# A change to a kernel

A Trainium2 kernel in Tile. Each change is traced through the code before it is run; then its result is given, and at the end why.

## The reference

~~~python
import numpy as np
import jax
import jax.numpy as jnp
def _softmax(x, axis=-1):
    return jax.nn.softmax(x, axis=axis)
def _gelu(x):
    return jax.nn.gelu(x, approximate=True)
def _silu(x):
    return jax.nn.silu(x)
def _sigmoid(x):
    return jax.nn.sigmoid(x)
def _layernorm(x, axis=-1, eps=1e-5):
    m = jnp.mean(x, axis=axis, keepdims=True)
    v = jnp.var(x, axis=axis, keepdims=True)
    return (x - m) / jnp.sqrt(v + eps)
def _scatter_add(tgt, idx, src, axis=0):
    return tgt.at[idx].add(src)
def _segment_sum(src, seg, n):
    return jax.ops.segment_sum(src, seg, n)
kernel_name = 'mk_adj_preln_d1_adj_256_f98fdc'
def setup_inputs(seed: int = 0):
    np.random.seed(seed)
    _w = jnp.asarray
    def _rec_inputs():
        import jax
        import jax.numpy as jnp
        _gk = jax.random.key(seed)
        x = -0.0005207 + 1.001 * jax.random.normal(jax.random.fold_in(_gk, 1), (3327, 256), jnp.float32)
        _a = jax.random.bernoulli(jax.random.fold_in(_gk, 2), 0.00120228, (3327, 3327))
        _a = jnp.logical_or(_a, jnp.eye(3327, dtype=bool))
        _af = _a.astype(jnp.float32)
        _af = _af * jax.random.uniform(jax.random.fold_in(_gk, 3), (3327, 3327), jnp.float32, 0.05, 1)
        adj = _af
        return x, adj
    x, adj = _rec_inputs()
    def _L0_gnn_setup():
        import jax, jax.numpy as jnp
        import numpy as np
        D_IN = 256
        D_ATTN = 64
        STEPS = 2
        TOP_P = 0.9
        TAU = 1.0
        LN_EPS = 1e-05
        N_NODES = 8192
        def _top_p_attention(X, W1, W2, W3):
            q = X @ W1.T @ W2.T
            k = X @ W3.T
            logits = q @ k.T / TAU
            probs = jax.nn.softmax(logits, axis=-1)
            idx = jnp.argsort(-probs, axis=-1)
            sp = jnp.take_along_axis(probs, idx, axis=-1)
            cs = jnp.cumsum(sp, axis=-1)
            keep_sorted = cs - sp < TOP_P
            rows = jnp.arange(probs.shape[0])[:, None]
            mask = jnp.zeros(probs.shape, dtype=bool).at[rows, idx].set(keep_sorted)
            A = probs * mask
            return A / jnp.maximum(A.sum(-1, keepdims=True), 1e-12)
        key = jax.random.key(seed)
        ks = jax.random.split(key, 8)
        N, d, da, steps = (N_NODES, D_IN, D_ATTN, STEPS)
        X = jax.random.normal(ks[0], (N, d), dtype=jnp.float32)
        S = jax.random.uniform(ks[1], (N, N), dtype=jnp.float32)
        W1 = jax.random.normal(ks[2], (da, d), dtype=jnp.float32) / np.sqrt(d)
        W2 = jax.random.normal(ks[3], (da, da), dtype=jnp.float32) / np.sqrt(da)
        W3 = jax.random.normal(ks[4], (da, d), dtype=jnp.float32) / np.sqrt(d)
        U1 = jax.random.normal(ks[5], (steps, d, d), dtype=jnp.float32) / np.sqrt(d)
        U2 = jax.random.normal(ks[6], (steps, d, d), dtype=jnp.float32) / np.sqrt(d)
        ln_g = jnp.ones((d,), dtype=jnp.float32)
        ln_b = jnp.zeros((d,), dtype=jnp.float32)
        return {'X': X, 'S': S, 'W1': W1, 'W2': W2, 'W3': W3, 'U1': U1, 'U2': U2, 'ln_g': ln_g, 'ln_b': ln_b}
    _L0_gnn_all = _L0_gnn_setup()
    _L0_gnn_in = {k: v for k, v in _L0_gnn_all.items() if k in ('W1', 'W2', 'W3', 'U1', 'U2', 'ln_g', 'ln_b', )}
    del _L0_gnn_all
    return {
        "x": x,
        "adj": adj,
        "L0_gnn_W1": _L0_gnn_in["W1"],
        "L0_gnn_W2": _L0_gnn_in["W2"],
        "L0_gnn_W3": _L0_gnn_in["W3"],
        "L0_gnn_U1": _L0_gnn_in["U1"],
        "L0_gnn_U2": _L0_gnn_in["U2"],
        "L0_gnn_ln_g": _L0_gnn_in["ln_g"],
        "L0_gnn_ln_b": _L0_gnn_in["ln_b"],
    }
def reference(x, adj, L0_gnn_W1, L0_gnn_W2, L0_gnn_W3, L0_gnn_U1, L0_gnn_U2, L0_gnn_ln_g, L0_gnn_ln_b):
    import jax
    import jax.numpy as jnp
    def _L0_gnn_ref(X, S, W1, W2, W3, U1, U2, ln_g, ln_b):
        import jax, jax.numpy as jnp
        import numpy as np
        D_IN = 256
        D_ATTN = 64
        STEPS = 2
        TOP_P = 0.9
        TAU = 1.0
        LN_EPS = 1e-05
        N_NODES = 8192
        def _top_p_attention(X, W1, W2, W3):
            q = X @ W1.T @ W2.T
            k = X @ W3.T
            logits = q @ k.T / TAU
            probs = jax.nn.softmax(logits, axis=-1)
            idx = jnp.argsort(-probs, axis=-1)
            sp = jnp.take_along_axis(probs, idx, axis=-1)
            cs = jnp.cumsum(sp, axis=-1)
            keep_sorted = cs - sp < TOP_P
            rows = jnp.arange(probs.shape[0])[:, None]
            mask = jnp.zeros(probs.shape, dtype=bool).at[rows, idx].set(keep_sorted)
            A = probs * mask
            return A / jnp.maximum(A.sum(-1, keepdims=True), 1e-12)
        N = X.shape[0]
        R = S + jnp.eye(N, dtype=X.dtype)
        R = R / R.sum(-1, keepdims=True)
        Z = jnp.zeros_like(X)
        Xf = X
        Xa = X
        for n in range(STEPS):
            A = _top_p_attention(Xa, W1, W2, W3)
            Xf = R @ Xf
            Xa = A @ Xa
            Z = Z + Xf @ U1[n].T + Xa @ U2[n].T
        h = X + Z
        mu = h.mean(-1, keepdims=True)
        var = jnp.mean((h - mu) ** 2, axis=-1, keepdims=True)
        return (h - mu) / jnp.sqrt(var + LN_EPS) * ln_g + ln_b
    h = jnp.maximum(_layernorm(x, axis=-1), 0.0)
    x = x + _L0_gnn_ref(h, adj, L0_gnn_W1, L0_gnn_W2, L0_gnn_W3, L0_gnn_U1, L0_gnn_U2, L0_gnn_ln_g, L0_gnn_ln_b)
    return x
~~~

## The kernel

This version passes the check below. Parts that the changes do not touch are left out, as marked.

~~~python
import math
from contextlib import ExitStack
import concourse.bass as bass
import concourse.tile as tile
from concourse import mybir
from concourse.masks import make_identity
from concourse._compat import with_exitstack
F32 = mybir.dt.float32
I32 = mybir.dt.int32
I16 = mybir.dt.int16
U8 = mybir.dt.uint8
AF = mybir.ActivationFunctionType
ALU = mybir.AluOpType
AX = mybir.AxisListType
PSUM = bass.MemoryType.PSUM
P = 128
N = 3327
D = 256
DA = 64
NT = (N + P - 1) // P
NP = NT * P
ND = D // P
TOP_P = 0.9
LN_EPS = 1e-5
SCALE = 1.9
BITS = 27
FIRST = 2.0 ** -7
# ... lines 28 to 42 left out
):
    nc = tc.nc
    const = ctx.enter_context(tc.tile_pool(name="const", bufs=1))
    nodes = ctx.enter_context(tc.tile_pool(name="nodes", bufs=1))
    epool = ctx.enter_context(tc.tile_pool(name="e", bufs=4))
    scan = ctx.enter_context(tc.tile_pool(name="scan", bufs=1))
    adjp = ctx.enter_context(tc.tile_pool(name="adjp", bufs=2))
    tpool = ctx.enter_context(tc.tile_pool(name="tpool", bufs=2))
    row = ctx.enter_context(tc.tile_pool(name="row", bufs=2))
    small = ctx.enter_context(tc.tile_pool(name="small", bufs=4))
    ps_l = ctx.enter_context(tc.tile_pool(name="ps_l", bufs=2, space=PSUM))
    ps_t = ctx.enter_context(tc.tile_pool(name="ps_t", bufs=2, space=PSUM))
    ps_a = ctx.enter_context(tc.tile_pool(name="ps_a", bufs=1, space=PSUM))
    ps_r = ctx.enter_context(tc.tile_pool(name="ps_r", bufs=1, space=PSUM))
    ps_m = ctx.enter_context(tc.tile_pool(name="ps_m", bufs=2, space=PSUM))
    x0 = nodes.tile([P, NT, D + 1], F32, tag="x0", name="x0")
    xf1 = nodes.tile([P, NT, D], F32, tag="xf1", name="xf1")
    xa1 = nodes.tile([P, NT, D + 1], F32, tag="xa1", name="xa1")
    kT = nodes.tile([DA, NP], F32, tag="kT", name="kT")
    rrs = nodes.tile([P, NT], F32, tag="rrs", name="rrs")
# ... lines 63 to 67 left out
    ident = const.tile([P, P], F32, tag="ident", name="ident")
    make_identity(nc, ident)
    w1 = const.tile([P, ND, DA], F32, tag="w1", name="w1")
    w3 = const.tile([P, ND, DA], F32, tag="w3", name="w3")
    w2 = const.tile([DA, DA], F32, tag="w2", name="w2")
# ... lines 73 to 75 left out
    u1 = const.tile([P, 2, ND, D], F32, tag="u1", name="u1")
    u2 = const.tile([P, 2, ND, D], F32, tag="u2", name="u2")
    gam = const.tile([P, D], F32, tag="gam", name="gam")
    bet = const.tile([P, D], F32, tag="bet", name="bet")
# ... lines 80 to 86 left out
    mhalf = const.tile([P, 1], F32, tag="mhalf", name="mhalf")
    nc.gpsimd.memset(mhalf, -0.5)
    def mean_rstd(rows):
        st = small.tile([P, 6], F32, tag="bn", name="st")
        mv = small.tile([P, 2], F32, tag="mv", name="mv")
        rstd = small.tile([P, 1], F32, tag="rstd", name="rstd")
        nc.vector.bn_stats(st, rows)
        nc.vector.bn_aggr(mv, st)
        nc.gpsimd.tensor_scalar(rstd, mv[:, 1:2], LN_EPS, None, ALU.add)
        nc.gpsimd.tensor_tensor(rstd, rstd, mhalf, ALU.pow)
        return mv[:, 0:1], rstd
    def transposed(rows):
        pt = ps_t.tile([P, 4, P], F32, tag="pt", name="pt")
        for c in range(ND):
            nc.tensor.transpose(pt[:, c, :], rows[:, c * P : (c + 1) * P], ident)
        xT = row.tile([P, ND, P], F32, tag="xT", name="xT", bufs=4)
        nc.scalar.copy(xT, pt[:, :ND, :])
        return xT
    def weights(xa, t, z):
        xT = transposed(xa[:, t, :D])
        pq = ps_m.tile([P, D], F32, tag="pm", name="pq")
        for c in range(ND):
            nc.tensor.matmul(pq[:DA, :P], w1[:, c, :], xT[:, c, :], start=c == 0, stop=c == ND - 1)
        q1 = row.tile([DA, P], F32, tag="q1", name="q1")
        nc.scalar.copy(q1, pq[:DA, :P])
        pq2 = ps_m.tile([P, D], F32, tag="pm", name="pq2")
        nc.tensor.matmul(pq2[:DA, :P], w2, q1, start=True, stop=True)
        qT = row.tile([DA, P], F32, tag="qT", name="qT")
        nc.scalar.copy(qT, pq2[:DA, :P])
        e = epool.tile([P, NP], F32, tag="e", name="e")
        for j in range(0, NP, 512):
            w = min(512, NP - j)
            pl = ps_l.tile([P, 512], F32, tag="pl", name="pl")
            nc.tensor.matmul(pl[:, :w], qT, kT[:, j : j + w], start=True, stop=True)
            nc.scalar.copy(e[:, j : j + w], pl[:, :w])
        bias = small.tile([P, 1], F32, tag="bias", name="bias")
# ... lines 123 to 127 left out
    def nucleus(es, z):
        n = len(es)
        thr = small.tile([P, 2], F32, tag="thr", name="thr")
        cand = small.tile([P, 2], F32, tag="cand", name="cand")
        ncand = small.tile([P, 2], F32, tag="ncand", name="ncand")
        over = small.tile([P, 2], F32, tag="over", name="over")
        cnt = small.tile([P, 2], F32, tag="cnt", name="cnt")
        mass = small.tile([P, 2], F32, tag="mass", name="mass")
        low = small.tile([P, 2], I32, tag="low", name="low")
# ... lines 137 to 139 left out
        for k in range(BITS - 1, -1, -1):
            nc.vector.tensor_scalar(ncand, cand, -1.0, None, ALU.mult)
            for a in range(n):
                ja = scan.tile([P, NP], U8, tag="ja", name="ja")
                nc.scalar.activation(ja, es[a], AF.Relu, bias=ncand[:, a : a + 1],
                                     accum_out=over[:, a : a + 1])
                jv = scan.tile([P, NP], U8, tag="jv", name="jv")
# ... lines 147 to 154 left out
        rc = small.tile([P, 2], F32, tag="rc", name="rc")
        nc.vector.reciprocal(rc, cand)
        nc.vector.tensor_scalar(ncand, cand, -1.0, None, ALU.mult)
        lim = small.tile([P, 2], F32, tag="lim", name="lim")
        for a in range(n):
# ... lines 160 to 163 left out
            eq = scan.tile([P, NP], U8, tag="jv", name="eq")
            nc.vector.tensor_scalar(eq, e, cand[:, c], None, ALU.is_equal)
            nth = scan.tile([P, NP], I16, tag="nth", name="nth")
# ... lines 167 to 173 left out
    def attend(e, xa, dst):
        pa = ps_a.tile([P, D + 1], F32, tag="pa", name="pa")
        for j0 in range(0, NT, 4):
            w = min(4, NT - j0)
            pt = ps_t.tile([P, 4, P], F32, tag="pt", name="pt")
            for j in range(w):
                nc.tensor.transpose(pt[:, j, :], e[:, (j0 + j) * P : (j0 + j + 1) * P], ident)
            eT = tpool.tile([P, 4, P], F32, tag="eT", name="eT", bufs=3)
# ... lines 182 to 185 left out
        ra = small.tile([P, 1], F32, tag="ra", name="ra")
        nc.vector.reciprocal(ra, pa[:, D : D + 1])
        nc.scalar.mul(dst, pa[:, :D], ra)
    def diffuse(xf, t, w, dst):
        pr = ps_r.tile([P, D + 1], F32, tag="pr", name="pr")
        half = NT // 2
        for h in range(2):
            at = adjp.tile([P, half, P], F32, tag="at", name="at")
# ... lines 194 to 198 left out
        if w > D:
            rs = small.tile([P, 1], F32, tag="rs", name="rs")
# ... lines 201 to 208 left out
    def finish(t, xf2, xa2):
# ... lines 210 to 215 left out
        pz = ps_m.tile([P, D], F32, tag="pm", name="pz")
# ... lines 217 to 220 left out
        y = row.tile([P, D], F32, tag="y", name="y")
        nc.vector.tensor_tensor(y, pz, x0[:, t, :D], ALU.add)
        xr = row.tile([P, D], F32, tag="xr", name="xr")
# ... lines 224 to 232 left out
    for step in range(2):
        xa = (x0, xa1)[step]
        xf = (x0, xf1)[step]
        for t in range(NT):
            xT = transposed(xa[:, t, :D])
            pk = ps_m.tile([P, D], F32, tag="pm", name="pk")
# ... lines 239 to 242 left out
        def start(g):
            z = small.tile([P, 2], F32, tag="z", name="z")
            return z, [weights(xa, t, z[:, i : i + 1]) for i, t in enumerate(groups[g])]
        ready = start(0)
        for g, ts in enumerate(groups):
# ... lines 248 to 251 left out
            for t in ts:
                if step == 0:
                    diffuse(xf, t, D + 1, xf1[:, t, :])
                else:
                    xf2s.append(row.tile([P, D], F32, tag="xf2", name="xf2"))
                    diffuse(xf, t, D, xf2s[-1])
            nucleus(es, z)
            for i, t in enumerate(ts):
                if step == 0:
                    attend(es[i], xa, xa1[:, t, :D])
                else:
                    xa2 = row.tile([P, D], F32, tag="xa2", name="xa2")
# ... lines 264 to 266 left out
BIG = 1.0e30
SEG = 168
NSEG = -(-NP // SEG)
ROUNDS = (5, 6)
PG = (0.72168716, 3.51308980, -3.48705157)
PK = (3.57528079, -2.54929187, 0.86603878)
OFFSET = (18.0, 14.0)
TOPK = 8 * max(ROUNDS)
LNY = 0.25 * math.log(0.72)
SQG, SQK = ((c[0], c[1] / (2 * c[0]), c[2] - c[1] ** 2 / (4 * c[0])) for c in (PG, PK))
HALF = NT // 2
PARTS = -(-NT // 4)
AHEAD = (2, 2)
COUNTED = [t for t in range(NT - 2) if t % 2 == 0]
MADE = 13
HALVES = 9
FIRST = 8 * P
CUT = 4
AD = 4
DIRECT = 4
LIST = 16
KT = DIRECT + 2
IN_ORDER = mybir.DependencyInfo(mybir.DependencyClass.NoSync, mybir.DependencyReason.DATA)
NONE = NP - 1
@with_exitstack
def guess_graph_layer(ctx, tc, x, adj, w1t, w2t, w3t, u1t, u2t, ln_g, ln_b, out, flag):
    nc = tc.nc
    const = ctx.enter_context(tc.tile_pool(name="const", bufs=1))
    nodes = ctx.enter_context(tc.tile_pool(name="nodes", bufs=1))
    scan = ctx.enter_context(tc.tile_pool(name="scan", bufs=1))
    adjp = ctx.enter_context(tc.tile_pool(name="adjp", bufs=3))
    tpool = ctx.enter_context(tc.tile_pool(name="tpool", bufs=3))
    row = ctx.enter_context(tc.tile_pool(name="row", bufs=1))
    dram = ctx.enter_context(tc.tile_pool(name="dram", bufs=1, space=bass.MemoryType.DRAM))
    small = ctx.enter_context(tc.tile_pool(name="small", bufs=4))
    ps_l = ctx.enter_context(tc.tile_pool(name="ps_l", bufs=2, space=PSUM))
    ps_t = ctx.enter_context(tc.tile_pool(name="ps_t", bufs=2, space=PSUM))
    ps_a = ctx.enter_context(tc.tile_pool(name="ps_a", bufs=1, space=PSUM))
    ps_r = ctx.enter_context(tc.tile_pool(name="ps_r", bufs=1, space=PSUM))
    V, G, S, PE = nc.vector, nc.gpsimd, nc.scalar, nc.tensor
    rows_of = lambda t: min(P, N - t * P)
    valid = lambda t: 0 <= t < NT
    S.preload_act_table_set("natural_log_exp_and_others")
    x0 = nodes.tile([P, NT, D], F32, tag="x0", name="x0")
    xw = nodes.tile([P, NT, D], F32, tag="xw", name="xw")
    both = nodes.tile([P, 2, HALF, P], F32, tag="both", name="both")
    after = nodes.tile([P, HALF, P], F32, tag="after", name="after")
# ... lines 314 to 317 left out
    es = [nodes.tile([P, NP], F32, tag=f"e{k}", name=f"e{k}") for k in range(4)]
    es += [x0.rearrange("p t d -> p (t d)")[:, k * NP : (k + 1) * NP] for k in range(2)]
    rrs = nodes.tile([P, NT], F32, tag="rrs", name="rrs")
# ... lines 321 to 324 left out
    ident = const.tile([P, P], F32, tag="ident", name="ident")
    make_identity(nc, ident)
    wk = const.tile([P, ND, 3 * DA], F32, tag="wk", name="wk")
# ... lines 328 to 331 left out
    w2d = const.tile([P, P], F32, tag="w2d", name="w2d")
    for h in range(2):
        for c in range(2):
            nc.sync.dma_start(w2d[h * DA : (h + 1) * DA, c * DA : (c + 1) * DA], w2t)
    u1 = const.tile([P, ND, 2, D], F32, tag="u1", name="u1")
    u2 = const.tile([P, ND, 2, D], F32, tag="u2", name="u2")
    gam = const.tile([P, D], F32, tag="gam", name="gam")
    bet = const.tile([P, D], F32, tag="bet", name="bet")
    uh = es[3][:, : 4 * (2 * D + 1)].rearrange("p (n d) -> p n d", n=4)
    G.memset(uh[:, :, 2 * D :], 1.0)
    for e in (es[0], es[1], es[3]):
        G.memset(e[:, N:NP], 0.0)
    half = const.tile([P, 4], F32, tag="half", name="half")
    for k, c in enumerate((-0.5, 0.5, -1.0, -0.5)):
        G.memset(half[:, k : k + 1], c)
    law = const.tile([P, 7, NT], F32, tag="law", name="law")
    one = const.tile([P, 8], F32, tag="one", name="one")
    for k, c in enumerate((1.0, -1.0, 5.0e-4, SQG[1], SQK[1], math.log(10.0), LNY, 1.0e-12)):
        G.memset(one[:, k : k + 1], c)
    of_s = const.tile([P, 4], F32, tag="of_s", name="of_s")
    for k, c in enumerate((SQG[0], SQG[2], -SQK[0], -SQK[2])):
        G.memset(of_s[:, k : k + 1], c)
    ones = const.tile([P, 1], F32, tag="ones", name="ones")
    G.memset(ones, 1.0)
    fl = const.tile([P, 1], F32, tag="fl", name="fl")
    G.memset(fl, 0.0)
    gsum = const.tile([DA, DA + 1], F32, tag="gsum", name="gsum")
    G.memset(gsum, 0.0)
    krs = const.tile([P, 2, DA + 1], F32, tag="krs", name="krs")
    G.memset(krs[:, :, DA : DA + 1], 1.0)
    upto = const.tile([P, P], F32, tag="upto", name="upto")
    G.memset(upto, 1.0)
    G.affine_select(upto, upto, pattern=[[1, P]], compare_op=ALU.is_gt, fill=0.0, base=0,
                    channel_multiplier=-1)
    place = const.tile([P, P], F32, tag="place", name="place")
    G.iota(place, pattern=[[1, P]], base=0, channel_multiplier=0, allow_small_or_imprecise_dtypes=True)
    part = const.tile([P, 1], F32, tag="part", name="part")
    G.iota(part, pattern=[[1, 1]], base=0, channel_multiplier=1, allow_small_or_imprecise_dtypes=True)
    back = const.tile([P, NT], F32, tag="back", name="back")
    G.iota(back, pattern=[[-1, NT]], base=NONE, channel_multiplier=-NT, allow_small_or_imprecise_dtypes=True)
    lists = const.tile([P, NT, LIST + 1], F32, tag="lists", name="lists")
    over = const.tile([P, NT], F32, tag="over", name="over")
    index = const.tile([P, NT, DIRECT + 1], I32, tag="index", name="index")
    ax = dram.tile([NT, P, D], F32, tag="ax", name="ax")
    bx = dram.tile([P, NT, D + 1], F32, tag="bx", name="bx")
    vx = dram.tile([P, NT, D], F32, tag="vx", name="vx")
    sx = dram.tile([NT, P, D], F32, tag="sx", name="sx")
    cx = dram.tile([NT, P, KT * P], F32, tag="cx", name="cx")
    qm = const.tile([P, 2, 2 * DA + 2], F32, tag="qm", name="qm")
    rec = const.tile([P, 2, 4, NT], F32, tag="rec", name="rec")
    bb = const.tile([P, TOPK + 1], F32, tag="bb", name="bb")
    G.memset(bb[:, 0:1], 0.0)
    w2x = const.tile([P, P], F32, tag="w2x", name="w2x")
    def spread_of(rows):
        st = small.tile([P, 6], F32, tag="bn", name="st")
        mv = small.tile([P, 2], F32, tag="mv", name="mv")
        V.bn_stats(st, rows)
        V.bn_aggr(mv, st)
        return mv
    def inverse(mv):
        rstd = small.tile([P, 1], F32, tag="rstd", name="rstd")
        G.tensor_scalar(rstd, mv[:, 1:2], LN_EPS, None, ALU.add)
        G.tensor_tensor(rstd, rstd, half[:, :1], ALU.pow)
        return rstd
    def transposed(rows, pt=None, xT=None):
        if pt is None:
            pt = ps_t.tile([P, 4, P], F32, tag="pt", name="pt")
        for c in range(ND):
            PE.transpose(pt[:, c, :], rows[:, c * P : (c + 1) * P], ident)
        if xT is None:
            xT = tpool.tile([P, ND, P], F32, tag="xT", name="xT", bufs=2)
        S.copy(xT, pt[:, :ND, :])
        return xT
    def prep(xT, t):
        j, h = divmod(t, 2)
        pk = ps_t.tile([P, 4, P], F32, tag="pt", name="pk")
# ... lines 408 to 421 left out
        pg = ps_t.tile([P, 4, P], F32, tag="pt", name="pg")
        PE.matmul(pg[:DA, 0, : DA + 1], kr[:, :DA], kr, start=True, stop=True)
        gt = small.tile([DA, DA + 1], F32, tag="gt", name="gt", bufs=2)
        S.copy(gt, pg[:DA, 0, : DA + 1])
        G.tensor_tensor(gsum, gsum, gt, ALU.add)
    def moments(step, gram):
        gs = small.tile([DA, DA + 1], F32, tag="gs", name="gs", bufs=1)
        n = sum(rows_of(t) for t in COUNTED)
        V.tensor_scalar(gs, gram, 1.0 / n, None, ALU.mult)
        pq = ps_t.tile([P, 4, P], F32, tag="pt", name="pq")
        PE.matmul(pq[:, 0, : DA + 1], w2x[:DA, :], gs, start=True, stop=True)
        V.tensor_copy(qm[:, step, :DA], w2d[:, :DA])
        V.tensor_copy(qm[:, step, DA : DA + 1], pq[:, 0, DA : DA + 1])
        V.tensor_copy(qm[:, step, DA + 1 : 2 * DA + 1], pq[:, 0, :DA])
        V.tensor_scalar(qm[:, step, 2 * DA + 1 :], pq[:, 0, DA : DA + 1], -1.0, None, ALU.mult)
    def project(step, t, queries=True, law=True):
        qp = query_at(t)
        pq = ps_t.tile([P, 4, P], F32, tag="pt", name="pq")
# ... lines 440 to 445 left out
        if queries:
            qT = tpool.tile([P, P], F32, tag="qT", name="qT", bufs=3)
# ... lines 448 to 450 left out
        mq = small.tile([P, 2 * DA + 2], F32, tag="mq", name="mq", bufs=2)
        S.copy(mq, pm)
        yield
        ms = small.tile([P, 9], F32, tag="ms", name="ms")
# ... lines 455 to 464 left out
    def laws(ts):
        at = lambda k, a, b: law[:, k, a:b]
        few_of = [ts[h::2][n : n + 3] for n in range(0, len(ts), 3) for h in range(2)]
        for few in filter(len, few_of):
            pq = ps_t.tile([P, 4, P], F32, tag="pt", name="pq")
            pm = pq.rearrange("p a b -> p (a b)")[:, : 3 * (2 * DA + 2)].rearrange("p (t n) -> p t n", t=3)
            for k, t in enumerate(few):
                PE.matmul(pm[:, k, :], query_of(t), qm[query_at(t), 1, :], start=True, stop=True)
            wide = scan.tile([P, NP], F32, tag="w", name="wide")
            mq = wide[:, : 3 * (2 * DA + 2)].rearrange("p (t n) -> p t n", t=3)
            V.tensor_copy(mq[:, : len(few)], pm[:, : len(few)])
            V.tensor_copy(law[:, 2, few[0] : few[-1] + 1 : 2], mq[:, : len(few), DA])
            for k, t in enumerate(few):
                V.scalar_tensor_tensor(mq[:, k, : DA + 1], mq[:, k, : DA + 1], 1.0, mq[:, k, DA + 1 :],
                                       ALU.mult, ALU.mult, accum_out=at(1, t, t + 1))
            yield
        a, b = ts[0], ts[-1] + 1
        s, var, m = (at(k, a, b) for k in range(3))
        S.activation(s, var, AF.Ln, bias=con(7))
        S.activation(s, s, AF.Exp, scale=0.5)
        for k, c in ((3, SQG[0]), (4, SQG[2]), (5, -SQK[0]), (6, -SQK[2])):
            G.tensor_scalar(at(k, a, b), s, c, 1.0e-4, ALU.mult, ALU.add)
        G.tensor_tensor(at(4, a, b), at(4, a, b), var, ALU.add)
        G.tensor_tensor(at(4, a, b), at(4, a, b), m, ALU.add)
        G.tensor_scalar(m, m, 0.25, LNY - 0.25 * math.log(0.1 / N), ALU.mult, ALU.add)
        G.tensor_scalar(var, var, 0.125, None, ALU.mult)
        G.tensor_tensor(var, var, m, ALU.add)
    def law_of(t):
        return lambda k: law[:, {7: 1, 8: 4}.get(k, k), t : t + 1]
    def weights(step, t, live, known=True):
# ... lines 495 to 501 left out
        r["za"] = za = small.tile([P, CUT + 1], F32, tag="za", name="za")
# ... lines 503 to 505 left out
        for n in range(CUT):
            c = n * wd
            pl = ps_l.tile([P, 2, 512], F32, tag="pl", name="pl")
# ... lines 509 to 521 left out
    def guessed(r, g):
        r["col"] = col = lambda k: g[:, k : k + 1]
        ms = r["ms"]
        S.activation(r["za"], r["za"], AF.Copy, accum_out=r["Z"])
        S.activation(col(0), r["Z"], AF.Ln)
        S.activation(col(2), col(0), AF.Relu, scale=-0.25, bias=ms(7))
        S.activation(col(2), col(2), AF.Exp, scale=-1.0, bias=con(6))
        S.activation(col(3), col(2), AF.Square, bias=con(3))
        S.activation(col(9), col(3), AF.Exp, scale=ms(3), bias=ms(8))
        return col
    def con(k):
        return one[:, k : k + 1]
    def through(e, f, guess, sign, total):
        ja = scan.tile([P, NP], U8, tag="ja", name="ja")
        S.activation(ja, e, f, bias=guess, scale=sign, accum_out=total)
    def measured_once(r):
        e, ms = r["e"], r["ms"]
        col = guessed(r, small.tile([P, 17], F32, tag="g", name="g"))
        S.activation(col(4), col(2), AF.Square, bias=con(4))
        S.activation(col(11), col(4), AF.Identity, scale=ms(5), bias=ms(6))
        S.activation(col(1), col(0), AF.Exp, scale=-1.0, bias=con(5))
# ... lines 543 to 547 left out
        oa = small.tile([P, 3], F32, tag="oa", name="oa")
# ... lines 549 to 554 left out
        S.activation(col(6), col(4), AF.Ln, scale=col(1), bias=con(2))
        S.activation(col(3), col(4), AF.Square, scale=col(1), bias=con(1))
        S.activation(col(3), col(3), AF.Ln, scale=0.5, bias=col(10))
        S.activation(col(3), col(3), AF.Identity, scale=-1.0, bias=col(6))
        S.activation(col(3), col(3), AF.Exp, scale=col(11))
# ... lines 560 to 565 left out
    def measured_twice(r):
        e, ms = r["e"], r["ms"]
        col = guessed(r, small.tile([P, 18], F32, tag="g", name="g"))
        S.activation(col(1), col(0), AF.Exp, scale=-1.0, bias=con(5))
        S.activation(col(11), col(2), AF.Square, bias=con(4))
# ... lines 571 to 573 left out
        oa = small.tile([P, 3], F32, tag="oa", name="oa")
# ... lines 575 to 580 left out
        S.activation(col(6), col(4), AF.Ln, scale=col(1), bias=con(2))
        S.activation(col(6), col(6), AF.Exp, scale=col(11))
        S.activation(col(13), col(6), AF.Copy, scale=col(9))
# ... lines 584 to 594 left out
        S.activation(col(2), d1, AF.Abs, scale=col(1), bias=con(1))
        S.activation(col(2), col(2), AF.Ln, scale=0.2, bias=col(10))
        S.activation(col(3), d1, AF.Ln, scale=col(1), bias=con(2))
        S.activation(col(2), col(2), AF.Identity, scale=-1.0, bias=col(3))
# ... lines 599 to 603 left out
        S.activation(col(3), col(2), AF.Exp, scale=col(11))
# ... lines 605 to 607 left out
    def measured(step, r):
        return measured_twice(r) if step else measured_once(r)
    def settle(step, t, r):
        e, col, Z = r["e"], r["col"], r["Z"]
        n = 8 * ROUNDS[step]
        d2 = small.tile([P, 1], F32, tag="d2", name="d2")
        need = small.tile([P, 1], F32, tag="need", name="need")
        w = scan.tile([P, NP], F32, tag="w", name="w")
        V.scalar_tensor_tensor(w, e, col(16), e, ALU.is_lt, ALU.mult, accum_out=d2)
        V.tensor_scalar(need, Z, -0.1, d2, ALU.mult, ALU.add)
        yield
        cand = small.tile([P, NSEG * 8], F32, tag="cand", name="cand", bufs=1)
# ... lines 620 to 633 left out
        cum = small.tile([P, TOPK], F32, tag="cum", name="cum", bufs=1)
        V.tensor_tensor_scan(cum[:, :n], bb[:, :n], bb[:, :n], 0.0, ALU.add, ALU.max)
        dr = small.tile([P, TOPK], F32, tag="dr", name="dr", bufs=1)
# ... lines 637 to 640 left out
        r["ra"] = ra = small.tile([P, 1], F32, tag="ra", name="ra")
        if t in (0, NT - 1):
            rb = small.tile([P, 1], F32, tag="rb", name="rb", bufs=1)
# ... lines 644 to 652 left out
    def prove(step):
        v8, t, tn, Z = (rec[:, step, k, :] for k in range(4))
        ok = small.tile([P, NT], F32, tag="cum", name="ok", bufs=1)
        o2 = small.tile([P, NT], F32, tag="dr", name="o2", bufs=1)
# ... lines 657 to 664 left out
        f = small.tile([P, 1], F32, tag="f", name="f")
# ... lines 666 to 674 left out
    class Sums:
        def __init__(self, step, live, xa, ahead):
            self.step, self.live, self.xa, self.ahead = step, live, xa, ahead
            self.turned, self.eT, self.out = 0, {}, {}
        def turn(self, g, made):
            while self.turned <= min(g + self.ahead, PARTS * (made + 1) - 1):
                t, k = divmod(self.turned, PARTS)
                e, j0 = self.live[self.step, t]["e"], 4 * k
                w = min(4, NT - j0)
                pt = ps_t.tile([P, 4, P], F32, tag="pt", name="pt")
                for j in range(w):
                    PE.transpose(pt[:, j, :], e[:, (j0 + j) * P : (j0 + j + 1) * P], ident)
                eT = tpool.tile([P, 4, P], F32, tag="eT", name="eT", bufs=3)
                S.copy(eT[:, :w, :], pt[:, :w, :])
                self.eT[self.turned] = eT
                self.turned += 1
        def sum(self, g):
            t, k = divmod(g, PARTS)
            if k == 0:
                self.pa = ps_a.tile([P, 2 * D], F32, tag="pa", name="pa")[:, :D]
# ... lines 695 to 703 left out
            dst = row.tile([P, D], F32, tag="xa", name="xa", bufs=2)
# ... lines 705 to 708 left out
    def listed():
        for t in range(NT):
            fm = small.tile([P, NT], F32, tag="fm", name="fm", bufs=2)
            size = HALF if t < HALVES else AD
            for j0 in range(0, NT, size):
                n = min(size, NT - j0)
                at = (roomy[(2 * t + j0 // HALF) % 4] if t < HALVES else
                      adjp.tile([P, AD, P], F32, tag="at", name="at", bufs=2))
# ... lines 717 to 727 left out
            of = small.tile([P, LIST], F32, tag="of", name="of", bufs=2)
# ... lines 729 to 732 left out
    def packed(t):
        assert t in done
        ls, ov = lists[:, t, :], over[:, t : t + 1]
        pb = ps_t.tile([P, 4, P], F32, tag="pt", name="pb")
        PE.matmul(pb[:, 0, :1], upto, ov, start=True, stop=True)
        S.copy(ls[:, LIST:], pb[:, 0, :1])
        yield
        ohs[t] = oh = small.tile([P, P], F32, tag="oh", name="oh", bufs=2)
        V.tensor_scalar(oh, place, ov, ls[:, LIST:], ALU.subtract, ALU.is_lt)
        V.scalar_tensor_tensor(oh, place, ls[:, LIST:], oh, ALU.is_ge, ALU.mult)
    def gathered(t):
        oh = ohs.pop(t)
        ls, n = lists[:, t, :], LIST - DIRECT
        po = ps_t.tile([P, 4, P], F32, tag="pt", name="po")
        PE.matmul(po[:, 0, : n + 1], oh, ls[:, DIRECT:], start=True, stop=True)
        lo = small.tile([P, n], F32, tag="lo", name="lo", bufs=2)
        S.copy(lo, po[:, 0, :n])
        nth = small.tile([P, 1], F32, tag="nth", name="nth")
        S.activation(nth, po[:, 0, n : n + 1], AF.Identity, scale=-1.0, bias=part)
        yield
        of = small.tile([P, LIST], F32, tag="of", name="of", bufs=2)
        V.scalar_tensor_tensor(of[:, :n], place[:, :n], nth, lo, ALU.is_equal, ALU.mult, accum_out=nth)
        G.tensor_scalar(index[:, t, DIRECT:], nth, -1.0, float(NONE), ALU.mult, ALU.add)
        ac = adjp.tile([P, KT, P], F32, tag="ac", name="ac", bufs=2)
        nc.sync.dma_start(ac[:, KT - 1, :], adj[t, :, t, :])
        acs[t] = ac
        G.tensor_tensor(ac[:, KT - 1, :], ac[:, KT - 1, :], ident, ALU.add)
        rows = adj.rearrange("t p j r -> (t p j) r")
        for k in range(KT - 1):
            G.indirect_dma_start(out=ac[:, k, :], out_offset=None, in_=rows,
                                 in_offset=bass.IndirectOffsetOnAxis(ap=index[:, t, k : k + 1], axis=0),
                                 element_offset=t * P * NT * P)
        run(fetched(bx, t, D + 1))
    def fetched(table, t, w):
        xgs[t] = xg = adjp.tile([P, KT - 1, D + 1], F32, tag="xg", name="xg", bufs=2)
        rows = table.rearrange("p j d -> (p j) d")
        for k in range(KT - 1):
            G.indirect_dma_start(out=xg[:, k, :w], out_offset=None, in_=rows,
                                 in_offset=bass.IndirectOffsetOnAxis(ap=index[:, t, k : k + 1], axis=0))
            yield
    def diffuse(ac, xg, own, w):
        pr = ps_r.tile([P, 2 * D], F32, tag="pr", name="pr")
        for k in range(KT):
            PE.matmul(pr[:, :w], ac[:, k, :], own if k == KT - 1 else xg[:, k, :w],
                      start=k == 0, stop=k == KT - 1)
            if k < KT - 1:
                yield
        return pr
    def first_end(t):
        aT = transposed(live.pop(("r", t)))
        yield
        pz = ps_r.tile([P, 2 * D], F32, tag="pr", name="pz")
        for c in range(ND):
            PE.matmul(pz, aT[:, c, :], u2[:, c].rearrange("p n d -> p (n d)"), start=c == 0, stop=c == ND - 1)
        S.copy(xw[:, t, :], pz[:, D:])
        sv = row.tile([P, D], F32, tag="sv", name="sv", bufs=2)
        S.copy(sv, pz[:, :D])
        G.tensor_tensor(sv, sv, x0[:, t, :], ALU.add)
        nc.sync.dma_start(sx[t], sv)
        yield
        yield from prep(aT, t)
    def finish(t, y, pa, ra):
        V.scalar_tensor_tensor(y, pa, ra, y, ALU.mult, ALU.add)
        yield
        mv = spread_of(y)
        yield
        xr = row.tile([P, D], F32, tag="xr", name="xr", bufs=1)
        nc.sync.dma_start(xr, x[t * P : (t + 1) * P])
        rstd = inverse(mv)
        nm = small.tile([P, 1], F32, tag="nm", name="nm")
# ... lines 803 to 815 left out
    def proof():
        prove(1)
        yield
        pf = ps_t.tile([P, 4, P], F32, tag="pt", name="pf")
        PE.matmul(pf[:1, 0, :1], fl, ones, start=True, stop=True)
        V.tensor_copy(flag, pf[:1, 0, :1])
    live, ohs, acs, xgs, done, early = {}, {}, {}, {}, [], {}
    none = iter(())
    def run(work, n=99):
        for _ in range(n):
            next(work, None)
    def returned(work):
        while True:
            try:
                next(work)
            except StopIteration as end:
                return end.value[1]
    hT = xw.rearrange("p t (c r) -> p t c r", r=P)
    def products():
        for t in range(NT):
            pool, tag = ((ps_r, "pr"), (ps_a, "pa"))[t % 2]
            pz = pool.tile([P, 2 * D], F32, tag=tag, name="pz")
            for c in range(ND):
                PE.matmul(pz, hT[:, t, c, :], u1[:, c].rearrange("p n d -> p (n d)"),
                          start=c == 0, stop=c == ND - 1)
            u = uh[:, t % 4, :]
            (V.tensor_copy if t < MADE and t % 2 or t >= MADE and t % 3 == 0 else S.copy)(u[:, : 2 * D], pz)
            nc.sync.dma_start(ax[t], u[:, :D])
            nc.sync.dma_start(bx[:, t, :], u[:, D:])
            yield
    wide = scan.tile([P, NP], F32, tag="w", name="wide")
    roomy = [e[:, k * HALF * P : (k + 1) * HALF * P].rearrange("p (j r) -> p j r", r=P)
             for e in (wide, es[2]) for k in range(2)]
    lister, product = listed(), products()
    begun = [weights(0, t, live, False) for t in range(3)]
    pgram = ps_a.tile([P, 2 * D], F32, tag="pa", name="pgram")
    scaled, turned, made = {}, {}, {}
    for q in range(HALF + 5):
        if 0 <= q - 3 < HALF:
            k, pk = q - 3, made.pop(q - 3)
            V.tensor_copy(both[:, :, k, :], pk[:, :2, :])
            if 2 * k in COUNTED:
                V.tensor_copy(krs[:, k % 2, :DA], pk[:, 2, :DA])
        if q < HALF:
            mv = small.tile([P, 2, 2], F32, tag="mv2", name="mv2", bufs=2)
            rn = small.tile([P, 2, 2], F32, tag="rn2", name="rn2", bufs=3)
            for h in range(2):
                st = small.tile([P, 6], F32, tag="bn", name="st")
                V.bn_stats(st, x0[:, 2 * q + h, :])
                V.bn_aggr(mv[:, h, :], st)
            G.tensor_scalar(rn[:, 0, :], mv[:, :, 1], LN_EPS, None, ALU.add)
            G.tensor_tensor(rn[:, 0, :], rn[:, 0, :], half[:, 0::3], ALU.pow)
            G.tensor_tensor(rn[:, 1, :], mv[:, :, 0], rn[:, 0, :], ALU.mult)
            G.tensor_scalar(rn[:, 1, :], rn[:, 1, :], -1.0, None, ALU.mult)
            scaled[q] = rn
        if q >= 5:
            run(lister, 1)
        if 0 <= q - 2 < HALF:
            k, pt = q - 2, turned.pop(q - 2)
            S.copy(hT[:, 2 * k : 2 * k + 2].rearrange("p t c r -> p (t c) r"), pt)
            pk = ps_t.tile([P, 4, P], F32, tag="pt", name="pk")
            for h in range(2):
# ... lines 878 to 884 left out
        if 0 <= q - 1 < HALF:
            k, rn = q - 1, scaled.pop(q - 1)
            pt = ps_t.tile([P, 4, P], F32, tag="pt", name="pt")
# ... lines 888 to 906 left out
        if q == 10:
            pw = ps_t.tile([P, 4, P], F32, tag="pt", name="pw")
# ... lines 909 to 920 left out
    def spread(step, t):
        rr = rrs[:, t : t + 1]
        own = row.tile([P, D + 1], F32, tag="own", name="own", bufs=2)
        nc.sync.dma_start(*((own[:, :D], vx[:, t, :]) if step else (own, bx[:, t, :])))
        s1 = row.tile([P, D], F32, tag="s1", name="s1", bufs=4)
        nc.sync.dma_start(s1, (sx if step else ax)[t])
        a, w = acs.pop(t), D + 1 - step
        pr = yield from diffuse(a, xgs.pop(t), own[:, :w], w)
        if step == 0:
            nc.sync.dma_start(cx[t], a.rearrange("p k r -> p (k r)"))
        yield
        if step == 0:
            V.reciprocal(rr, pr[:, D : D + 1])
        V.scalar_tensor_tensor(s1, pr[:, :D], rr, s1, ALU.mult, ALU.add)
        if step == 0:
            nc.sync.dma_start(vx[:, t, :], s1)
        else:
            live["f", t] = s1
    def refetch(t):
        acs[t] = adjp.tile([P, KT, P], F32, tag="ac", name="ac", bufs=2)
        nc.sync.dma_start(acs[t].rearrange("p k r -> p (k r)"), cx[t])
        yield from fetched(vx, t, D)
    PLAN = (("mdsssa", "mcdsssa", "edawwp", "msda", "mpdea", "gdwwq", "emgq"),
            ("llcmss", "lnms", "lwwnfd", "lcmdsssggggg", "fsmwqdf", "llmdf", "lmwd"))
    LAST = {NT - 1: ("cfss", "cn", "nd", "sss", "fdddddsf", "f", ""), NT: ("c", "", "", "ff", "ff", "fv", "f"),
            NT + 1: ("fv", "f", "", "", "f", "f", "f")}
    OPEN = {-1: ("llcmss", "lnms", "lwwnfd", "lcmdsssggggg", "fmgswqdf", "llmdf", "lmwfdm"),
            0: ("cmssggg", "nms", "wwnfd", "cmdsss", "fsmgwqdf", "mdf", "mwd"),
            1: ("cmss", "nms", "wwnfd", "cmdsssggggg", "fsmwqdf", "mgdf", "mwd")}
    OPEN[2] = OPEN[3] = OPEN[1]
    fetching = itertools.chain(*(refetch(t) for t in range(NT)))
    LATE = (1, 4)
    BLOCKS = ({}, {1: (0, 1), 2: ()})
    trace, begin = nc.cur_bb.bb.instructions, len(nc.cur_bb.bb.instructions)
    work = dict(m=none, d=none, f=none)
    later = {}
    ordered = []
    for step in range(2):
        sums = Sums(step, live, xw if step else x0, AHEAD[step])
        for i in range(-1, NT + 2):
# ... lines 961 to 969 left out
            work.update(
                n=work["m"],
                c=work["d"],
                d=settle(step, i, live[step, i]) if valid(i) else none,
                m=measured(step, live[step, i + 1]) if valid(i + 1) else none,
                s=spread(step, i - 2 + 2 * step) if valid(i - 2 + 2 * step) else none,
                w=later.pop((step, i + 2), none),
                e=first_end(i - 2) if step == 0 and valid(i - 2) else none,
                a=itertools.islice(lister, 9 if i else 3) if step == 0 else none,
                p=packed(i + 1) if step == 0 and i >= 0 and valid(i + 1) else none,
                g=fetching if step else gathered(i) if valid(i) else none,
                b=none, q=none, v=proof() if step and i == NT else work.get("v", none),
                l=laws(range(3, NT)) if step and i == -1 else work["l"] if step and i == 0 else none,
            )
            if i >= 0 and valid(i + 3):
                later[step, i + 3] = weights(step, i + 3, live)
                work["q"] = itertools.islice(later[step, i + 3], 2 - step)
            if step == 0 and i >= NT - 2 and i < NT + 1:
                work["w"] = itertools.islice(begun[i - NT + 2], CUT - 1)
            if step == 0 and i >= NT - 3 and i < NT:
                work["q"] = itertools.islice(begun[i - NT + 3], 1)
            if i == -1:
                work["w"] = begun[1] if step == 0 else itertools.chain(begun[1], begun[2])
            if step == 0 and i == 0:
                work["w"] = begun[2]
            if step == 0 and i < 1:
                work["b"] = itertools.islice(product, MADE if i else NT)
            for k in range(PARTS):
                g = PARTS * (i - 1) + k - LATE[step]
                summing = valid(g // PARTS)
                if step and valid((g + AHEAD[1]) // PARTS):
                    sums.turn(g + (k == 2), min(i, NT - 1))
                for c in "bb" + ({**OPEN, **LAST}.get(i, PLAN[1]) if step else PLAN[0])[k]:
                    next(work[c], None)
                if summing and not step:
                    sums.turn(g, min(i, NT - 1))
                for n in BLOCKS[step].get(k, (0,)) if summing else ():
                    ended = sums.sum(g + n)
                    if ended and step == 0:
                        live["r", ended[0]] = ended[1]
                    elif ended:
                        work["f"] = finish(ended[0], live.pop(("f", ended[0])), *ended[1])
            if step == 1 and i == -1:
                run(work["m"])
            if step == 0 and i == -1:
                G.memset(es[2][:, N:NP], 0.0)
            if step and i < 1:
                next(fetching)
            for c in ("lcnwqsepb" if i > -1 else "cnwqsepb") if step else "cmwqsepgb":
                run(work[c])
            if step == 0 and i == NT:
                moments(1, gsum)
                for t in range(3):
                    live[1, t]["ms"] = returned(project(1, t, queries=False))
    run(work["f"])
    for engine, since in ((PE.engine, begin), (S.engine, begin), (V.engine, begin), (G.engine, ordered[0])):
        queue = [i for i in trace[since:] if i.engine == engine]
        for one_, next_ in zip(queue, queue[1:]):
            tc.add_manual_dep(next_, one_.name, IN_ORDER, reason="order of the text")
@with_exitstack
def tile_graph_layer(ctx, tc, *args):
    keep = ctx.enter_context(tc.tile_pool(name="keep", bufs=1))
    flag = keep.tile([1, 1], I32, tag="flag", name="flag")
    guess_graph_layer(tc, *args, flag)
    failed = tc.nc.values_load(flag[0:1, 0:1], min_val=0, max_val=1 << 20)
    with tc.If(failed > 0):
        search_graph_layer(tc, *args)
def kernel(x, adj, L0_gnn_W1, L0_gnn_W2, L0_gnn_W3, L0_gnn_U1, L0_gnn_U2, L0_gnn_ln_g, L0_gnn_ln_b):
# ... lines 1038 to 1057 left out
    for name, a in given.items():
        a = np.ascontiguousarray(a)
        arrays[f"in_{name}"] = a
        args.append(nc.dram_tensor(f"in_{name}", a.shape, mybir.dt.from_np(a.dtype), kind="ExternalInput").ap())
    args.append(nc.dram_tensor("out_0", (N, D), F32, kind="ExternalOutput").ap())
# ... lines 1063 to 1067 left out
~~~

## The check

Each version is built for the chip and then run in the instruction-level simulator with its race detector on. The run must end, and the outputs must be finite and agree with the reference within bounds. A version can fail by a data race, a semaphore race, a deadlock, NaN or inf, wrong values, a read of memory that it has not written, or a refusal by the build. The simulator fills memory that was never written with NaN and refuses most reads of bytes that still belong to an earlier tile. Tile gives a tile its slot at its first write; tiles of one tag take their slots in the order in which the code first writes them, while other ready work may be reordered; a deadlock over slots is found when the kernel is built.

## Change 1, to the kernel above

~~~diff
--- before.py
+++ after.py
@@ -278,8 +278,7 @@
 PARTS = -(-NT // 4)
 AHEAD = (2, 2)
 COUNTED = [t for t in range(NT - 2) if t % 2 == 0]
-MADE = 13
-HALVES = 9
+HALVES = 7
 FIRST = 8 * P
 CUT = 4
 AD = 4
@@ -338,7 +337,9 @@
     gam = const.tile([P, D], F32, tag="gam", name="gam")
     bet = const.tile([P, D], F32, tag="bet", name="bet")
     uh = es[3][:, : 4 * (2 * D + 1)].rearrange("p (n d) -> p n d", n=4)
-    G.memset(uh[:, :, 2 * D :], 1.0)
+    uk = after.rearrange("p j r -> p (j r)")[:, : 3 * (2 * D + 1)].rearrange("p (n d) -> p n d", n=3)
+    for u in (uh, uk):
+        G.memset(u[:, :, 2 * D :], 1.0)
     for e in (es[0], es[1], es[3]):
         G.memset(e[:, N:NP], 0.0)
     half = const.tile([P, 4], F32, tag="half", name="half")
@@ -832,16 +833,23 @@
                 return end.value[1]
     hT = xw.rearrange("p t (c r) -> p t c r", r=P)
     def products():
-        for t in range(NT):
-            pool, tag = ((ps_r, "pr"), (ps_a, "pa"))[t % 2]
-            pz = pool.tile([P, 2 * D], F32, tag=tag, name="pz")
-            for c in range(ND):
-                PE.matmul(pz, hT[:, t, c, :], u1[:, c].rearrange("p n d -> p (n d)"),
-                          start=c == 0, stop=c == ND - 1)
-            u = uh[:, t % 4, :]
-            (V.tensor_copy if t < MADE and t % 2 or t >= MADE and t % 3 == 0 else S.copy)(u[:, : 2 * D], pz)
-            nc.sync.dma_start(ax[t], u[:, :D])
-            nc.sync.dma_start(bx[:, t, :], u[:, D:])
+        for s in range(HALF):
+            if s % 2:
+                pl = ps_l.tile([P, 2, 512], F32, tag="pl", name="pz")
+                pzs = [pl[:, h, :] for h in range(2)]
+            else:
+                pzs = [ps_r.tile([P, 2 * D], F32, tag="pr", name="pz"), ps_a.tile([P, 2 * D], F32, tag="pa", name="pz")]
+            for h in range(2):
+                for c in range(ND):
+                    PE.matmul(pzs[h], hT[:, 2 * s + h, c, :], u1[:, c].rearrange("p n d -> p (n d)"),
+                              start=c == 0, stop=c == ND - 1)
+            yield
+            for h, pz in enumerate(pzs):
+                t = 2 * s + h
+                u = uh[:, t % 4, :] if t < NT - 4 else uk[:, t % 3, :]
+                (V.tensor_copy if s < 4 or s % 2 else S.copy)(u[:, : 2 * D], pz)
+                nc.sync.dma_start(ax[t], u[:, :D])
+                nc.sync.dma_start(bx[:, t, :], u[:, D:])
             yield
     wide = scan.tile([P, NP], F32, tag="w", name="wide")
     roomy = [e[:, k * HALF * P : (k + 1) * HALF * P].rearrange("p (j r) -> p j r", r=P)
@@ -857,7 +865,7 @@
             if 2 * k in COUNTED:
                 V.tensor_copy(krs[:, k % 2, :DA], pk[:, 2, :DA])
         if q < HALF:
-            mv = small.tile([P, 2, 2], F32, tag="mv2", name="mv2", bufs=2)
+            mv = small.tile([P, 2, 2], F32, tag="mv2", name="mv2", bufs=4)
             rn = small.tile([P, 2, 2], F32, tag="rn2", name="rn2", bufs=3)
             for h in range(2):
                 st = small.tile([P, 6], F32, tag="bn", name="st")
@@ -868,7 +876,7 @@
             G.tensor_tensor(rn[:, 1, :], mv[:, :, 0], rn[:, 0, :], ALU.mult)
             G.tensor_scalar(rn[:, 1, :], rn[:, 1, :], -1.0, None, ALU.mult)
             scaled[q] = rn
-        if q >= 5:
+        if 5 <= q < 16:
             run(lister, 1)
         if 0 <= q - 2 < HALF:
             k, pt = q - 2, turned.pop(q - 2)
@@ -940,10 +948,13 @@
         acs[t] = adjp.tile([P, KT, P], F32, tag="ac", name="ac", bufs=2)
         nc.sync.dma_start(acs[t].rearrange("p k r -> p (k r)"), cx[t])
         yield from fetched(vx, t, D)
-    PLAN = (("mdsssa", "mcdsssa", "edawwp", "msda", "mpdea", "gdwwq", "emgq"),
+    PLAN = (("mdsssa", "mcdsssa", "edawwp", "msda", "mpdea", "gdawwq", "emgq"),
             ("llcmss", "lnms", "lwwnfd", "lcmdsssggggg", "fsmwqdf", "llmdf", "lmwd"))
     LAST = {NT - 1: ("cfss", "cn", "nd", "sss", "fdddddsf", "f", ""), NT: ("c", "", "", "ff", "ff", "fv", "f"),
             NT + 1: ("fv", "f", "", "", "f", "f", "f")}
+    BEGIN = {-1: ("mba", "mmbba", "mwwbba", "bmwwb", "", "", ""),
+             0: ("mdbba", "mcdbba", "medbwwbap", "mdabb", "mpdbwwba", "gdabbq", "qbb"),
+             1: ("mdsssbba", "mcdsssbba", "edbawwpg", "msda", "mpdea", "dawwq", "emgq")}
     OPEN = {-1: ("llcmss", "lnms", "lwwnfd", "lcmdsssggggg", "fmgswqdf", "llmdf", "lmwfdm"),
             0: ("cmssggg", "nms", "wwnfd", "cmdsss", "fsmgwqdf", "mdf", "mwd"),
             1: ("cmss", "nms", "wwnfd", "cmdsssggggg", "fsmwqdf", "mgdf", "mwd")}
@@ -975,10 +986,10 @@
                 s=spread(step, i - 2 + 2 * step) if valid(i - 2 + 2 * step) else none,
                 w=later.pop((step, i + 2), none),
                 e=first_end(i - 2) if step == 0 and valid(i - 2) else none,
-                a=itertools.islice(lister, 9 if i else 3) if step == 0 else none,
+                a=itertools.islice(lister, 5 + i % 2 if i > 0 else 6) if step == 0 else none,
                 p=packed(i + 1) if step == 0 and i >= 0 and valid(i + 1) else none,
-                g=fetching if step else gathered(i) if valid(i) else none,
-                b=none, q=none, v=proof() if step and i == NT else work.get("v", none),
+                g=fetching if step else itertools.chain(work.get("g", none), gathered(i)) if valid(i) else none,
+                b=none if step else product, q=none, v=proof() if step and i == NT else work.get("v", none),
                 l=laws(range(3, NT)) if step and i == -1 else work["l"] if step and i == 0 else none,
             )
             if i >= 0 and valid(i + 3):
@@ -992,14 +1003,12 @@
                 work["w"] = begun[1] if step == 0 else itertools.chain(begun[1], begun[2])
             if step == 0 and i == 0:
                 work["w"] = begun[2]
-            if step == 0 and i < 1:
-                work["b"] = itertools.islice(product, MADE if i else NT)
             for k in range(PARTS):
                 g = PARTS * (i - 1) + k - LATE[step]
                 summing = valid(g // PARTS)
                 if step and valid((g + AHEAD[1]) // PARTS):
                     sums.turn(g + (k == 2), min(i, NT - 1))
-                for c in "bb" + ({**OPEN, **LAST}.get(i, PLAN[1]) if step else PLAN[0])[k]:
+                for c in ({**OPEN, **LAST} if step else BEGIN).get(i, PLAN[step])[k]:
                     next(work[c], None)
                 if summing and not step:
                     sums.turn(g, min(i, NT - 1))
@@ -1015,7 +1024,7 @@
                 G.memset(es[2][:, N:NP], 0.0)
             if step and i < 1:
                 next(fetching)
-            for c in ("lcnwqsepb" if i > -1 else "cnwqsepb") if step else "cmwqsepgb":
+            for c in ("lcnwqsepb" if i > -1 else "cnwqsepb") if step else "cmwqsep" + "gb" * (i > 0):
                 run(work[c])
             if step == 0 and i == NT:
                 moments(1, gsum)
~~~

### Trace

1. Hunks in order.
 - `MADE` goes; `HALVES` 9 → 7.
 - `uk` is a view of `after`, 3 × 513 floats; its ones columns are memset along with those of `uh` (in `es[3]`).
 - `products()` handles tiles in pairs. Even `s` uses tags `pr` and `pa`; odd `s` uses a two-bank `pl` tile. A yield now splits matmuls from evacuation, and `t >= NT-4` goes to `uk`.
 - `mv2` gets 4 buffers.
 - The prologue calls `lister` for `5 <= q < 16`.
 - `PLAN[0]` gains an `a`; `BEGIN` gives letters for i = -1, 0, 1.
 - The dict changes `a`, `g` (chained) and `b`; the closing run skips `g` and `b` until i > 0.

2. Sizes. N = 3327 gives NT = 26, NP = 3328, HALF = 13, PARTS = 7. `uk` needs 1539 of the 1664 floats of `after`. A half of `pl` is 512 fp32, one 2 KiB bank, which the Trainium skill's PSUM page gives as the limit for one matmul. Banks: `pl` 2 × 2, `pt` 2, `pa` 1, `pr` 1, in all 8, as before. ScalarE and VectorE may read PSUM. `mv2` grows by two small buffers.

3. Trips of `product`. Call 2s+1 issues the matmuls of pair s; call 2s+2 evacuates it; 26 calls in all. The `b` letters number 1+2+2+2 = 7 at i = -1, then 14 at i = 0 (total 21), then 2+2+1 at i = 1 (total 26). Call 26, the evacuation and stores of tiles 24 and 25, is the `b` in `"edbawwpg"`.

4. Does any gather read `bx` before all its rows are stored? `gathered(0)` gets one `next` at i = 0, in `"gdabbq"`, stopping at its yield before the fetch. The closing run omits `g` at i = 0. The chain carries the remainder to i = 1, where `g` stands after call 26 in the same string. The fetch is thus behind all 26 stores in the text, and Tile tracks that dependency. Column D comes from `u[:, D:]`, whose ones were memset in both `uh` and `uk`.

5. That same `next` exhausts `gathered(0)`, so the chain enters `gathered(1)`, which pops `ohs[1]`. `packed(1)` has its two calls at i = 0, in `"medbwwbap"` and `"mpdbwwba"`, so the entry exists. `packed(2)` makes its `oh` later, at k = 4. The `g` in `"emgq"` and the run at i = 1 finish `gathered(1)` before `spread(0, 0)` starts at i = 2.

6. Does `packed` find its tile in `done`? The body of `listed` is partly left out; the earlier counts (13 + 5 = 18 = 2 × 9) fit one yield per chunk. Now 11 + 3 = 14 = 2 × 7, so the chunks through `wide` and `es[2]` end within i = -1. That is before the `es[2]` memset and before `begun[2]` at i = 0. At i = 24, k = 2, calls total 14 + 6 + 12·6 + 11·5 + 3 = 150, against 14 + 19·7 = 147 chunks. On that count the assertion holds, with a margin of 3.

7. PSUM order: `pa` and `pr`. At i = 1, k = 1, call 25 fills `pr` and `pa` for s = 12, and `sum(0)` then wants `pa` (one buffer). It waits for the ScalarE copy of call 26 at k = 2. Before that copy ScalarE has the copies of `turn`, whose transposes precede `sum(0)` on TensorE, and whatever `settle` issues, which shows no TensorE input. No cycle is visible.

8. PSUM order: `pl`. At i = -1, call 3 fills a `pl` for s = 1; `"mww"` runs before call 4 evacuates it. Two weight chunks need two more `pl` tiles from two slots, so the second waits for whichever slot comes free first: the first chunk's, or that of s = 1 at the VectorE copy of call 4. That copy follows VectorE work of `listed`, which needs neither chunk. The lines of `weights` that read the chunks are left out, but the printed accumulations are ScalarE's. At i = 0 and i = 1 each odd pair is evacuated before the next `ww`; one `q` call may fall between, and a slot remains for it.

9. Who else uses `after`? Its printed uses are only the declaration and `uk`. `prep` for the second step is partly left out; `first_end` first reaches it at i = 2, after call 26. Slots for tiles 22 to 25 are 1, 2, 0, 1, and the second use of slot 1 waits for the stores of tile 22 under Tile's tracking.

10. `es[3]` as staging against `es[3]` as the weights of tile 3. `uh` slots 0 and 1 are columns 0 to 1025. Tiles 20 and 21 land there at call 22, at i = 1, k = 0. Generator `weights(0, 3)` is made at i = 0 and gets two `q` calls, at k = 5 and k = 6, before call 22. Does the second `q` write `e`? `project` yields at least once, after `S.copy(mq, pm)`. With one yield there, and none before the loop in `weights`, the second call would write chunk 0, and the staging would overwrite part of it in order: finite, wrong values.
   With two yields before the first chunk, the four `w` calls of i = 1 are exactly the CUT = 4 chunks and begin after call 26. Step 1 also spends four `w` calls on four chunks, after one `q` call, so 2 + 4 in step 0 fits two earlier yields. A single yield with a tail call fits as well. The deciding lines (455 to 464, 495 to 501, 509 to 521) are left out, so this stays open.

11. `xw` is read as `hT` through call 25 and first rewritten by `first_end` at i = 2. Measured work keeps five `m` calls per trip plus the closing run, and `d` keeps its six calls at i = 0. `work["b"]` is harmless after exhaustion.

12. Forecast. The counts of `b`, `a`, `g` and `p` interlock exactly, and no printed line shows a certain fault. The riskiest access is the staging of tiles 20 and 21 in `es[3]` after the two `q` calls, safe if those calls end inside the projection, as the four-chunk count suggests. Should it fail, wrong values come first, with a slot deadlock on `pl` a lesser risk. A pass is the likelier result.

Verdict before the run: it passes the check (chance of passing: 64 in 100).

### Result

The version passed the check.

## Why change 1 passed

A near version produced NaN or inf:

~~~text
NonfiniteError: bx_181 has 1028 nan elements, 3.125% of the runs that the gather moves
~~~

From that version to this one:

~~~diff
--- before.py
+++ after.py
@@ -954,6 +954,6 @@
             NT + 1: ("fv", "f", "", "", "f", "f", "f")}
     BEGIN = {-1: ("mba", "mmbba", "mwwbba", "bmwwb", "", "", ""),
-             0: ("mdbba", "mcdbba", "medbwwbap", "mdabb", "mpdbwwba", "gdabbq", "gqbb"),
-             1: ("mdsssbba", "mcdsssbba", "edbawwpg", "msda", "mpdea", "gdawwq", "emgq")}
+             0: ("mdbba", "mcdbba", "medbwwbap", "mdabb", "mpdbwwba", "gdabbq", "qbb"),
+             1: ("mdsssbba", "mcdsssbba", "edbawwpg", "msda", "mpdea", "dawwq", "emgq")}
     OPEN = {-1: ("llcmss", "lnms", "lwwnfd", "lcmdsssggggg", "fmgswqdf", "llmdf", "lmwfdm"),
             0: ("cmssggg", "nms", "wwnfd", "cmdsss", "fsmgwqdf", "mdf", "mwd"),
~~~

The riskiest access was the gather of `bx` rows for tile 0, whose generator `gathered(0)` is started while `products()` is still storing them. `gathered(0)` stops at its `yield`; its second `next` ends in `run(fetched(bx, t, D + 1))`. Here `b` falls 7 times at i = -1, 14 times at i = 0, and five times at i = 1 up to `"edbawwpg"`. That string's `b` is call 26, which stores tiles 24 and 25, and its `g` follows. The omission of `g` from the closing run at i = 0 and the `itertools.chain` carry the remainder there.

The near version put a second `g` in `"gqbb"`, after 7 + 12 = 19 calls. Pair s is stored at call 2s + 2, so only tiles 0 to 17 were in `bx`; tiles 18 to 25 came later in the text. A gather moves 128 × 257 = 32896 elements, and the 1028 NaN are 4 × 257, or 3.125%: four of 128 rows, in those tiles; whether they are neighbours or the filler index `NONE`, whose row NP - 1 belongs to tile 25, is not shown. The rule comes from the code and the message: a dependency is recorded only on writes that the text has already issued, and the simulator's unwritten `bx` rows were NaN.

On a chip. No chip run of this version is shown, and a pass in the simulator leaves that open.

The trace in hindsight. Step 4 decided it, and its counts hold: 26 calls, then `g`. Step 8 is false in "one `q` call may fall between": pair s = 9 is filled by call 19, in `"gdabbq"`, and evacuated by call 20, in `"qbb"`; both `q` letters lie between them. The pass shows that no deadlock over `pl` follows; whether a slot remains depends on what the two `q` calls issue, in left-out lines. Steps 6, 8 and 10 rested on left-out lines (the yields of `listed`, `weights` and `project`). The pass settles the doubts about the `pl` slots and the `done` assertion, which the build would have shown, and makes it likely that the `es[3]` staging is safe.

To carry over. When a change interleaves a staged producer with an indirect gather of its DRAM table, count the producer's calls to the gather's place in the text and check that every row's store stands before it.
